# A change to a kernel

A Trainium2 kernel in raw Bass. Each change is traced through the code before it is run; then its result is given, and at the end why.

## The inputs

The reference program's inputs, by name, type and shape:

~~~text
x: float32 [1, 256, 256]
ctx_1024: float32 [1, 4096, 256]
fside_BxSxS2_0: float32 [1, 256, 4096]
mask_BxSxS2_ik1: int32 [1, 256, 4096]
mask_Bx1xS2_bf1: bool [1, 1, 4096]
L0_xattn_wq_k: float32 [256, 256]
L0_xattn_wq_b: float32 [256]
L0_xattn_wk_k: float32 [256, 256]
L0_xattn_wk_b: float32 [256]
L0_xattn_wv_k: float32 [256, 256]
L0_xattn_wv_b: float32 [256]
L0_xattn_wo_k: float32 [256, 256]
L0_xattn_wo_b: float32 [256]
L0_attn_Wq: float32 [256, 256]
L0_attn_Wk: float32 [256, 256]
L0_attn_Wv: float32 [256, 256]
L0_attn_Wo: float32 [256, 256]
L0_ffn_router_w: float32 [256, 8]
L0_ffn_router_b: float32 [8]
L0_ffn_expert_w: float32 [8, 256, 256]
L0_ffn_expert_b: float32 [8, 256]
L1_xattn_wq_kernel: float32 [256, 256]
L1_xattn_wq_bias: float32 [256]
L1_xattn_wk_kernel: float32 [256, 256]
L1_xattn_wk_bias: float32 [256]
L1_xattn_wv_kernel: float32 [256, 256]
L1_xattn_wv_bias: float32 [256]
L1_xattn_wo_kernel: float32 [256, 256]
L1_xattn_wo_bias: float32 [256]
L1_attn_g: float32 [1, 1, 256]
L1_attn_b: float32 [1, 1, 256]
L1_attn_w_qkv: float32 [256, 3072]
L1_attn_w_out: float32 [1024, 256]
L1_attn_b_out: float32 [256]
L1_ffn_Wg: float32 [8, 256]
L1_ffn_W1: float32 [8, 512, 256]
L1_ffn_W2: float32 [8, 256, 512]
L1_ffn_W3: float32 [8, 512, 256]
L2_xattn_Wk: float32 [256, 256]
L2_xattn_bk: float32 [256]
L2_xattn_Wv: float32 [256, 256]
L2_xattn_bv: float32 [256]
L2_xattn_Wq: float32 [256, 256]
L2_xattn_bq: float32 [256]
L2_xattn_Wo: float32 [256, 256]
L2_xattn_bo: float32 [256]
L2_attn_W1: float32 [256, 256]
L2_attn_b1: float32 [256]
L2_attn_W2: float32 [256, 256]
L2_attn_b2: float32 [256]
L2_attn_W3: float32 [256, 256]
L2_attn_b3: float32 [256]
L2_attn_W4: float32 [256, 256]
L2_attn_b4: float32 [256]
L2_ffn_Wg: float32 [8, 256, 256]
L2_ffn_Wu: float32 [8, 256, 256]
L2_ffn_Wd: float32 [8, 256, 256]
L2_ffn_Wr: float32 [256, 8]
L2_ffn_temperature: float32 [1]
L3_xattn_Wq: float32 [256, 256]
L3_xattn_bq: float32 [256]
L3_xattn_Wk: float32 [256, 256]
L3_xattn_bk: float32 [256]
L3_xattn_Wv: float32 [256, 256]
L3_xattn_bv: float32 [256]
L3_xattn_Wo: float32 [256, 256]
L3_xattn_bo: float32 [256]
L3_attn_gamma: float32 [256]
L3_attn_beta: float32 [256]
L3_attn_Wg: float32 [256, 256]
L3_attn_bg: float32 [256]
L3_attn_Wc: float32 [256, 256]
L3_attn_bc: float32 [256]
L3_ffn_w1: float32 [256, 1024]
L3_ffn_b1: float32 [1024]
L3_ffn_w2: float32 [1024, 256]
L3_ffn_b2: float32 [256]
~~~

## The kernel

This version passes the check below. Parts that the changes do not touch are left out, as marked.

~~~python
import math
from contextlib import ExitStack
import concourse.bass as bass
from concourse import mybir
F32 = mybir.dt.float32
BF16 = mybir.dt.bfloat16
I32 = mybir.dt.int32
U32 = mybir.dt.uint32
U8 = mybir.dt.uint8
ALU = mybir.AluOpType
ACT = mybir.ActivationFunctionType
AX = mybir.AxisListType
P = 128
D = 256
NT = 256
QT = NT // P
CT = D // P
KEYS = 4096
KT = KEYS // P
H = 16
HD = D // H
LAYERS = 4
CHUNK = 512
NCHUNK = KEYS // CHUNK
GROUP = 4
NGROUP = KT // GROUP
# ... lines 27 to 33 stand in the diff
E = 8
EPS = 1e-5
PARTS_BESIDE = [3, 2, 2]
PAIRS = [(k, q) for k, n in enumerate(PARTS_BESIDE) for q in range(n)]
R_MAX = 96
R_MASK = R_MAX + 3
ROW_AT = [HD * i for i in range(6)] + [R_MASK + 1]
# ... lines 41 to 44 left out
class Sems:
    def __init__(self, nc, ctx, prefix):
        self.nc, self.prefix, self.made = nc, prefix, {}
        ctx.callback(self.clear)
# ... lines 49 to 56 left out
class Chain:
    def __init__(self, eng, sem):
        self.eng, self.sem, self.n = eng, sem, 0
    def __call__(self, ins):
        self.n += 1
        ins.then_inc(self.sem, 1)
        self.eng.wait_ge(self.sem, self.n)
def wait_apart(eng, sem, value, least):
    value = value if isinstance(value, int) else eng.to_reg(value)
    eng.wait_ge(sem, least)
    eng.wait_ge(sem, value)
class Count:
    def __init__(self):
        self.n = 0
# ... lines 71 to 75 left out
def norm_dve(c, dve, S, src, dst, n=0):
    for t in range(QT):
        dve.bn_stats(c.stats[:, t, :], src[:, t, :]).then_inc(S("norm_stats"), 1)
# ... lines 79 to 82 left out
    dve.tensor_scalar(c.var[:, :], c.moments[:, :, 1], EPS, None, ALU.add).then_inc(S("norm_var"), 1)
    dve.wait_ge(S("norm_rstd"), n + 1)
    for t in range(QT):
        dve.tensor_scalar(dst[:, t, :], src[:, t, :], c.moments[:, t, 0:1], c.rstd[:, t:t + 1],
                          ALU.subtract, ALU.mult).then_inc(S("norm_done"), 1)
def norm_pool(c, pool, S, n=0):
    pool.wait_ge(S("norm_var"), n + 1)
    pool.tensor_tensor(c.rstd[:, :], c.var[:, :], c.minus_half[:, :], ALU.pow).then_inc(S("norm_rstd"), 1)
def turn_pe(c, pe, S, src, bank, name):
    for ct in range(CT):
        for t in range(QT):
            ins = pe.transpose(c.ps[:, bank, ct * NT + t * P:ct * NT + (t + 1) * P],
                               src[:, t, ct * P:(ct + 1) * P], c.ident[:, :])
    ins.then_inc(S(name), 1)
def keep_warm(c, pe, n, bank=7):
    for _ in range(n):
        pe.matmul(c.ps[:, bank, :], c.identb[:, :], c.idle[:, :], start=True, stop=True)
def by_tokens_pe(c, pe, out, srcT, w, bias, n_ct=CT):
    for t in range(QT):
        if bias is not None:
            pe.matmul(out[t], c.ones[0:1, 0:P], bias, start=True, stop=False)
        for ct in range(n_ct):
            ins = pe.matmul(out[t], srcT[:, ct, t * P:(t + 1) * P], w[:, ct, :],
                            start=(ct == 0 and bias is None), stop=(ct == n_ct - 1))
    return ins
def add_stream_dve(c, dve, S, bank):
# ... lines 109 to 308 stand in the diff
        self.kop = ctx.enter_context(c.nc.sbuf_tensor("kop", [P, UNROLL, KEYS], BF16))
        self.vraw = ctx.enter_context(c.nc.sbuf_tensor("vraw", [P, UNROLL, KT * HD], F32))
        self.S = Sems(c.nc, ctx, "ops")
    def load_piece(self, eng, l, h, piece):
        u = h % UNROLL
        if piece < len(PAIRS):
            at = ROW_AT[piece]
# ... lines 316 to 320 left out
    def load(self, eng, l, h):
        for piece in range(len(PAIRS) + 1):
            self.load_piece(eng, l, h, piece)
    def load_first(self, eng, l):
        for h in range(UNROLL):
            self.load(eng, l, h)
    def load_q(self, eng, sem, heads):
# ... lines 328 to 333 stand in the diff
        S = Sems(nc, ctx, f"q{l}")
        sb = lambda name, shape, dt: ctx.enter_context(nc.sbuf_tensor(f"{name}_q{l}", shape, dt))
        qf = sb("qf", [P, CT * NT], F32)
        rest = sb("qrest", [P, 2, CT * NT], F32)
        qp = sb("qp", [P, 3, CT * NT], BF16)
        raw8 = sb("raw8", [1, KEYS], U8) if l == KEYED else None
        neg_row = sb("neg_row", [1, KEYS], BF16) if l == KEYED else None
        block = ctx.enter_context(nc.Block())
        @block.vector
        def _(dve):
            norm_dve(c, dve, S, c.x, c.xn)
            dve.memset(c.qop[96:P, :, :], 0.0).then_inc(S("qop_set"), 1)
            link = Chain(dve, S("q_step"))
            dve.wait_ge(S("q_scaled"), CT)
# ... lines 348 to 350 left out
            dve.tensor_tensor(qp[:, 2, :], rest[:, 0, :], qp[:, 1, :], ALU.subtract).then_inc(S("q_split"), 1)
        @block.gpsimd
        def _(pool):
            norm_pool(c, pool, S)
            if l == KEYED:
                pool.wait_ge(S("keymask_loaded"), 16)
                pool.wait_ge(S("norm_rstd"), 1)
                pool.tensor_scalar(neg_row[:, :], raw8[:, :], -1.0, -NEG, ALU.add, ALU.mult).then_inc(S("neg_made"), 1)
        @block.tensor
        def _(pe):
            keep_warm(c, pe, NORM_FILL)
            pe.wait_ge(S("norm_done"), QT)
            turn_pe(c, pe, S, c.xn, 0, "x_turned")
            pe.wait_ge(S("xT_ready"), 1)
            for mt in range(CT):
# ... lines 366 to 368 left out
                ins.then_inc(S("q_psum"), 1)
        @block.scalar
        def _(act):
            act.wait_ge(S("x_turned"), 1)
            act.activation(c.xT[:, :, :], c.ps[:, 0, :].rearrange("p (t n) -> p t n", t=CT), ACT.Copy)\
               .then_inc(S("xT_ready"), 1)
            for mt in range(CT):
                act.wait_ge(S("q_psum"), mt + 1)
                act.activation(qf[:, mt * NT:(mt + 1) * NT], c.ps[:, 1 + mt, 0:NT], ACT.Identity,
                               bias=c.bq[:, l, mt:mt + 1], scale=Q_SCALE).then_inc(S("q_scaled"), 1)
        @block.sync
        def _(sp):
            if l == KEYED:
                sp.dma_start(raw8[:, :], c.a["mask_keys"]).then_inc(S("keymask_loaded"), 16)
            sp.wait_ge(S("q_split"), 1)
            for part in range(3):
                sp.dma_start(c.qparts.rearrange("(s t e) h q -> s (e h) t q", s=3, t=CT)[part, :, :, :],
                             qp[:, part, :].rearrange("p (t q) -> p t q", t=CT)).then_inc(S("q_stored"), 16)
            sp.wait_ge(S("q_stored"), 48)
            sp.wait_ge(S("qop_set"), 1)
            c.ops.load_q(sp, c.ops.S("q_first"), slice(0, UNROLL))
            if l == KEYED:
                sp.dma_start(c.qop[R_MASK:R_MASK + 1, :, :], c.ops.kop[R_MAX:R_MAX + 1, 0, :]
                             .rearrange("o (h q) -> o h q", h=H)).then_inc(S("mask_placed"), 16)
# ... lines 393 to 397 left out
def attend(c, l, by_query, weighted, load_next=None):
    nc = c.nc
    SC = QT * NCHUNK
    W = 2 if weighted else 4
    NP = 2 * W
    AHEAD = 30 if weighted else 24
# ... lines 404 to 407 left out
    ops, kop, qop, vraw = c.ops, c.ops.kop, c.qop, c.ops.vraw
    with ExitStack() as ctx:
        S = Sems(nc, ctx, f"att{l}")
        sb = lambda name, shape, dt: ctx.enter_context(nc.sbuf_tensor(f"{name}_a{l}", shape, dt))
# ... lines 412 to 422 left out
        block = ctx.enter_context(nc.Block())
# ... lines 424 to 446 left out
        def _(pe):
            slots = Count()
            def loaded(h):
# ... lines 450 to 700 left out
        S = Sems(nc, ctx, f"o{l}")
        block = ctx.enter_context(nc.Block())
        @block.tensor
        def _(pe):
            turn_pe(c, pe, S, c.att, 0, "att_turned")
            pe.wait_ge(S("attT_ready"), 1)
            by_tokens_pe(c, pe, [c.ps[:, 1, t * D:(t + 1) * D] for t in range(QT)], c.xT, c.wo[:, :, :],
                         None).then_inc(S("out_psum"), 1)
        @block.scalar
        def _(act):
            act.wait_ge(S("att_turned"), 1)
            act.activation(c.xT[:, :, :], c.ps[:, 0, :].rearrange("p (t n) -> p t n", t=CT), ACT.Copy)\
               .then_inc(S("attT_ready"), 1)
        @block.vector
        def _(dve):
            dve.wait_ge(S("out_psum"), 1)
            add_stream_dve(c, dve, S, 1)
def turn_act(c, act, S, bank=0, n=0):
# ... lines 719 to 723 left out
def by_channels_pe(c, pe, out, w, srcT, bias=None, n_ct=CT):
    if bias is not None:
        pe.matmul(out, bias, c.ones[0:1, 0:NT], start=True, stop=False)
    for ct in range(n_ct):
        ins = pe.matmul(out, w(ct), srcT[:, ct, :], start=(ct == 0 and bias is None), stop=(ct == n_ct - 1))
# ... lines 729 to 732 left out
    def __init__(self, c, ctx):
        self.c = c
        self.S = Sems(c.nc, ctx, "taylor_w")
        sb = lambda name, shape: ctx.enter_context(c.nc.sbuf_tensor(f"t_{name}", shape, F32))
        self.wq = sb("wq", [P, CT, 4 * P])
        self.wk = sb("wk", [P, CT, 4 * P])
        self.wv = sb("wv", [P, CT, D])
        self.wo = sb("wo", [P, CT, D])
    def load(self, sp):
        for tile, name in ((self.wq, "q"), (self.wk, "k"), (self.wv, "v"), (self.wo, "o")):
            sp.dma_start(tile[:, :, :], tiles(self.c.a[f"t_w{name}"])).then_inc(self.S(name), 16)
# ... lines 744 to 747 left out
        S = Sems(nc, ctx, "taylor")
        sb = lambda name, shape, dt: ctx.enter_context(nc.sbuf_tensor(f"t_{name}", shape, dt))
        wq, wk, wv, wo = weights.wq, weights.wk, weights.wv, weights.wo
# ... lines 751 to 757 left out
        block = ctx.enter_context(nc.Block())
        @block.sync
        def _(sp):
            c.ops.load_first(sp, 1)
        @block.gpsimd
        def _(pool):
            norm_pool(c, pool, S)
            pool.memset(vop[:, :, :, HD:32], 0.0).then_inc(S("vop_zero"), 1)
            pool.wait_ge(S("vop_zero"), 1)
            pool.memset(vop[:, :, :, HD:HD + 1], 1.0).then_inc(S("vop_ones"), 1)
# ... lines 768 to 877 left out
    def __init__(self, c, ctx):
        self.c = c
        self.S = Sems(c.nc, ctx, "first_w")
        sb = lambda name, shape: ctx.enter_context(c.nc.sbuf_tensor(f"f_{name}", shape, F32))
        self.router = sb("router", [P, CT, E])
        self.router_b = sb("router_b", [P, E])
        self.bias = sb("bias", [E, D])
        self.w = sb("w", [P, E, CT, D])
    def load(self, sp):
        a = self.c.a
        sp.dma_start(self.router[:, :, :], tiles(a["f_router"])).then_inc(self.S("router"), 16)
        sp.dma_start(self.router_b[:, :], a["f_router_b"].to_broadcast((P, E))).then_inc(self.S("router_b"), 16)
        sp.dma_start(self.bias[:, :], a["f_bias"]).then_inc(self.S("bias"), 16)
        for e in range(E):
            sp.dma_start(self.w[:, e, :, :], tiles(a["f_w"][e, :, :])).then_inc(self.S(f"expert{e}"), 16)
# ... lines 893 to 896 left out
        S = Sems(nc, ctx, "first")
        sb = lambda name, shape, dt: ctx.enter_context(nc.sbuf_tensor(f"f_{name}", shape, dt))
# ... lines 899 to 909 left out
        block = ctx.enter_context(nc.Block())
        @block.gpsimd
        def _(pool):
            norm_pool(c, pool, S)
# ... lines 914 to 993 left out
def turn_scaled_act(c, act, S, gb, bank=0):
    act.wait_ge(S("turned"), 1)
    act.wait_ge(S("scales"), 16)
    for ct in range(CT):
# ... lines 998 to 1011 left out
        S = Sems(nc, ctx, "frames")
        sb = lambda name, shape, dt: ctx.enter_context(nc.sbuf_tensor(f"m_{name}", shape, dt))
# ... lines 1014 to 1020 left out
        mask = sb("mask", [P, 3 * P], F32)
# ... lines 1022 to 1030 left out
        block = ctx.enter_context(nc.Block())
        cols = [slice(0, P), slice(P, 3 * P)]
# ... lines 1033 to 1286 left out
    def __init__(self, c, ctx):
        self.c = c
        self.S = Sems(c.nc, ctx, "choose")
        sb = lambda name, shape, dt: ctx.enter_context(c.nc.sbuf_tensor(f"e_{name}", shape, dt))
        self.router = sb("router", [P, CT, E], F32)
        self.w1 = sb("w1", [P, E, CT, self.HIDDEN], F32)
    def load_group(self, sp, n, w, g, name):
        src = self.c.a[f"e_w{n}"].rearrange("e (t p) n -> p (e t) n", p=P)
# ... lines 1295 to 1303 left out
    w1, S = weights.w1, weights.S
# ... lines 1305 to 1312 left out
        sb = lambda name, shape, dt: ctx.enter_context(nc.sbuf_tensor(f"e_{name}", shape, dt))
# ... lines 1314 to 1339 left out
        block = ctx.enter_context(nc.Block())
        @block.sync
        def _(sp):
            for g in range(G):
                weights.load_group(sp, 3, w3, g, "up")
            for g in range(G):
                weights.load_group(sp, 2, w2, g, "down")
# ... lines 1347 to 1487 left out
        self.S = Sems(c.nc, ctx, "plain_w")
        sb = lambda name, shape: ctx.enter_context(c.nc.sbuf_tensor(f"s_{name}", shape, F32))
        self.w = sb("w", [P, 4, CT, D])
        self.bqk = sb("bqk", [P, 2, CT])
        self.bv = sb("bv", [P, D])
        self.bo = sb("bo", [P, D])
    def load(self, sp):
        a = self.c.a
        sp.dma_start(self.bqk[:, :, :], a["s_bqk"]).then_inc(self.S("bqk"), 16)
        sp.dma_start(self.bv[:, :], a["s_bv"].to_broadcast((P, D))).then_inc(self.S("bv"), 16)
        sp.dma_start(self.bo[:, :], a["s_bo"].to_broadcast((P, D))).then_inc(self.S("bias_loaded"), 16)
        for k in range(4):
            sp.dma_start(self.w[:, k, :, :], tiles(a["s_w"][k, :, :])).then_inc(self.S("weights"), 16)
def plain_attention(c, weights):
    nc = c.nc
    SCALE = D ** -0.5
    with ExitStack() as ctx:
        S = Sems(nc, ctx, "plain")
        sb = lambda name, shape, dt: ctx.enter_context(nc.sbuf_tensor(f"s_{name}", shape, dt))
        w = weights.w
        bq = sb("bq", [P, CT], F32)
# ... lines 1509 to 1517 left out
        block = ctx.enter_context(nc.Block())
        @block.sync
        def _(sp):
            c.ops.load_first(sp, 3)
# ... lines 1522 to 1525 left out
            pool.tensor_scalar(bq[:, :], weights.bqk[:, 0, :], SCALE, None, ALU.mult).then_inc(S("bias_scaled"), 1)
# ... lines 1527 to 1606 left out
        self.S = Sems(c.nc, ctx, "zone_w")
        sb = lambda name, shape: ctx.enter_context(c.nc.sbuf_tensor(f"z_{name}", shape, F32))
# ... lines 1609 to 1613 left out
    def load(self, sp):
        sp.dma_start(self.router[:, :, :], tiles(self.c.a["z_router"])).then_inc(self.S("router"), 16)
        sp.dma_start(self.temp[:, :], self.c.a["z_temp"].to_broadcast((P, 1))).then_inc(self.S("router"), 16)
        load_experts(self.c, sp, self.S, "z", self.w1, self.w3, self.w2)
# ... lines 1618 to 1623 left out
        S = Sems(nc, ctx, "zone")
        sb = lambda name, shape, dt: ctx.enter_context(nc.sbuf_tensor(f"z_{name}", shape, dt))
# ... lines 1626 to 1630 left out
        picked, second, share = te("picked"), te("second"), te("share")
# ... lines 1632 to 1638 left out
        block = ctx.enter_context(nc.Block())
        @block.gpsimd
        def _(pool):
            norm_pool(c, pool, S)
# ... lines 1643 to 1703 left out
class LastWeights:
# ... lines 1705 to 1707 left out
        self.S = Sems(c.nc, ctx, "last_w")
        sb = lambda name, shape: ctx.enter_context(c.nc.sbuf_tensor(name, shape, F32))
# ... lines 1710 to 1716 left out
    def load(self, sp):
        a, S = self.c.a, self.S
# ... lines 1719 to 1726 left out
def recurrence(c, weights):
    nc = c.nc
    with ExitStack() as ctx:
        S = Sems(nc, ctx, "gru")
        sb = lambda name, shape, dt: ctx.enter_context(nc.sbuf_tensor(f"r_{name}", shape, dt))
# ... lines 1732 to 1739 left out
        block = ctx.enter_context(nc.Block())
        @block.gpsimd
        def _(pool):
            pool.wait_ge(S("norm_var"), 2)
            pool.tensor_tensor(rstd[:, :, :], var[:, :, :], c.minus_half[:, :].unsqueeze(1).to_broadcast((P, 2, QT)), ALU.pow)\
                .then_inc(S("norm_rstd"), 1)
# ... lines 1746 to 1760 left out
        def _(act):
# ... lines 1762 to 1764 left out
            for ct in range(CT):
                act.activation(c.xT[:, ct, :], c.ps[:, 0, ct * NT:(ct + 1) * NT], ACT.Identity,
                               scale=weights.r_gb[:, 0, ct:ct + 1], bias=weights.r_gb[:, 1, ct:ct + 1])\
                   .then_inc(S("xT_ready"), 1)
            act.wait_ge(weights.S("gate_bias"), 16)
            for m in range(CT):
                act.wait_ge(S("z_psum"), m + 1)
                act.activation(z[:, m, :], c.ps[:, 1 + m, 0:NT], ACT.Sigmoid,
                               bias=weights.r_bias[:, 0, m:m + 1]).then_inc(S("z_ready"), 1)
# ... lines 1774 to 1808 left out
def feed_forward(c, weights):
    nc = c.nc
    HT = weights.HIDDEN // P
    with ExitStack() as ctx:
        S = Sems(nc, ctx, "ffn")
        sb = lambda name, shape, dt: ctx.enter_context(nc.sbuf_tensor(f"g_{name}", shape, dt))
# ... lines 1815 to 1817 left out
        block = ctx.enter_context(nc.Block())
        @block.gpsimd
        def _(pool):
            norm_pool(c, pool, S)
            pool.wait_ge(weights.S("b2"), 16)
            pool.wait_ge(S("norm_done"), QT)
            pool.tensor_tensor(c.x[:, :, :], c.x[:, :, :], weights.b2[:, :].unsqueeze(1).to_broadcast((P, QT, D)), ALU.add)\
                .then_inc(S("bias_added"), 1)
        @block.tensor
        def _(pe):
            keep_warm(c, pe, NORM_FILL)
            pe.wait_ge(S("norm_done"), QT)
            turn_pe(c, pe, S, c.xn, 0, "turned")
            pe.wait_ge(S("xT_ready"), 1)
# ... lines 1832 to 1841 left out
        def _(act):
            act.activation(warm[:, :], c.ones[:, 0:1], ACT.Gelu).then_inc(S("table"), 1)
# ... lines 1844 to 1850 left out
        def _(dve):
            norm_dve(c, dve, S, c.x, c.xn)
            dve.wait_ge(S("out_psum"), 1)
            dve.wait_ge(S("bias_added"), 1)
            add_stream_dve(c, dve, S, 7)
def program(nc, a, out, steps=None):
    ctx = ExitStack()
    with ctx:
        c = Core()
        c.nc, c.a = nc, a
        sb = lambda name, shape, dt: ctx.enter_context(nc.sbuf_tensor(name, shape, dt))
        c.ps = ctx.enter_context(nc.psum_tensor("ps", [P, 8, 512], F32))
        c.x = sb("x", [P, QT, D], F32)
        c.xn = sb("xn", [P, QT, D], F32)
        c.xT = sb("xT", [P, CT, NT], F32)
        c.att = sb("att", [P, QT, D], F32)
        c.bq = sb("bq", [P, LAYERS, CT], F32)
        c.bo = sb("bo", [P, D], F32)
        c.wq = sb("wq", [P, CT, D], F32)
        c.wo = sb("wo", [P, CT, D], F32)
        c.ident = sb("ident", [P, P], F32)
        c.identb = sb("identb", [P, P], BF16)
        c.fold = sb("fold", [P, 32], F32)
        c.idle = sb("idle", [P, CHUNK], BF16)
        c.ones = sb("ones", [P, NT], F32)
        c.minus_half = sb("minus_half", [P, QT], F32)
        c.tri = sb("tri", [P, 3 * P], F32)
        c.den16 = sb("den16", [P, 32], F32)
        c.count8 = sb("count8", [P, E], F32)
        c.count8_i = sb("count8_i", [P, E], I32)
        c.stats = sb("stats", [P, QT, 6], F32)
        c.moments = sb("moments", [P, QT, 2], F32)
        c.var = sb("var", [P, QT], F32)
        c.rstd = sb("rstd", [P, QT], F32)
        c.kparts = nc.dram_tensor("kparts", (LAYERS, 3, D, KEYS), BF16).ap()
# ... lines 1886 to 1905 stand in the diff
        with ExitStack() as beside:
            weights = ChosenExperts(c, beside)
            frames(c, weights.load_first)
            experts_choose(c, weights)
        with ExitStack() as beside:
            for_plain, for_zone = PlainWeights(c, beside), ZoneWeights(c, beside)
            def load_next(sp):
# ... lines 1913 to 1923 left out
def cross(c, l, by_query, weighted, load_next=None):
    with c.nc.sbuf_tensor(f"qop{l}", [P, H, NT], BF16) as c.qop:
        queries(c, l)
        attend(c, l, by_query, weighted, load_next)
    project_out(c, l)
def store(c, out):
    nc = c.nc
    with ExitStack() as ctx:
        S = Sems(nc, ctx, "end")
        block = ctx.enter_context(nc.Block())
        @block.sync
        def _(sp):
            sp.dma_start(out.rearrange("(t p) d -> p t d", p=P), c.x[:, :, :]).then_inc(S("stored"), 16)
            sp.wait_ge(S("stored"), 16)
# ... lines 1938 to 1949 left out
def lay_out(inputs, np):
    i = {k: np.asarray(v) for k, v in inputs.items()}
    stack = lambda names, turn=(): np.ascontiguousarray(
        np.stack([i[n].T if n in turn else i[n] for n in names]))
    names = {"q": ["L0_xattn_wq_k", "L1_xattn_wq_kernel", "L2_xattn_Wq", "L3_xattn_Wq"],
             "k": ["L0_xattn_wk_k", "L1_xattn_wk_kernel", "L2_xattn_Wk", "L3_xattn_Wk"],
             "v": ["L0_xattn_wv_k", "L1_xattn_wv_kernel", "L2_xattn_Wv", "L3_xattn_Wv"],
             "o": ["L0_xattn_wo_k", "L1_xattn_wo_kernel", "L2_xattn_Wo", "L3_xattn_Wo"]}
    bias = {w: [f"L0_xattn_w{w}_b", f"L1_xattn_w{w}_bias", f"L2_xattn_b{w}", f"L3_xattn_b{w}"] for w in "qkvo"}
# ... lines 1959 to 1965 stand in the diff
    out["gT"] = np.ascontiguousarray(i["fside_BxSxS2_0"][0].T)
    out["mask"] = i["mask_BxSxS2_ik1"][0]
    out["maskT"] = np.ascontiguousarray(i["mask_BxSxS2_ik1"][0].T)
    out["mask_keys"] = np.ascontiguousarray(i["mask_Bx1xS2_bf1"][0]).view(np.uint8)
    for w in "qk":
# ... lines 1971 to 1997 left out
    bq = np.stack([turned_heads(i[n]) for n in bias["q"]])
# ... lines 1999 to 2001 left out
~~~

## The check

Each version is built for the chip and then run in the instruction-level simulator with its race detector on. The run must end, and the outputs must be finite and agree with the reference within bounds. A version can fail by a data race, a semaphore race, a deadlock, NaN or inf, wrong values, a read of memory that it has not written, or a refusal by the build. The simulator fills memory that was never written with NaN and refuses most reads of bytes that still belong to an earlier tile.

## Change 1, to the kernel above

~~~diff
--- before.py
+++ after.py
@@ -27,7 +27,6 @@
 UNROLL = 4
 Q_SCALE = float(HD) ** -0.5
 KEYED = 2
-PRIMED = 1
 NORM_FILL, FOLD_FILL, TOP_FILL = 16, 6, 28
 SOFTMAX_FILL, SCAN_FILL = 12, 12
 NEG = -(2.0 ** 100)
@@ -109,200 +108,6 @@
     dve.tensor_tensor(c.x[:, :, :], c.ps[:, bank, :].rearrange("p (t d) -> p t d", t=QT), c.x[:, :, :],
                       ALU.add).then_inc(S("x_added"), 1)
     dve.wait_ge(S("x_added"), 1)
-def constants(c):
-    nc = c.nc
-    with ExitStack() as ctx:
-        S = Sems(nc, ctx, "const")
-        block = ctx.enter_context(nc.Block())
-        @block.sync
-        def _(sp):
-            sp.dma_start(c.x[:, :, :], c.a["x"].rearrange("(t p) d -> p t d", p=P)).then_inc(S("loaded"), 16)
-            sp.dma_start(c.bq[:, :, :], c.a["bq4"]).then_inc(S("bias_loaded"), 16)
-            sp.dma_start(c.wq[:, :, :], c.a["wq4"][0, :, :].rearrange("(t p) n -> p t n", p=P)).then_inc(S("loaded"), 16)
-            sp.wait_ge(S("loaded"), 32)
-        @block.vector
-        def _(dve):
-            dve.wait_ge(S("bias_loaded"), 16)
-            dve.tensor_scalar(c.bq[:, :, :], c.bq[:, :, :], Q_SCALE, None, ALU.mult).then_inc(S("bias_scaled"), 1)
-        @block.gpsimd
-        def _(pool):
-            for k, (tile, value) in enumerate([(c.ident, 0.0), (c.identb, 0.0), (c.idle, 0.0), (c.fold, 0.0), (c.ones, 1.0),
-                                               (c.minus_half, -0.5), (c.tri, 0.5), (c.den16, 0.0)]):
-                pool.memset(tile[:, :], value).then_inc(S("filled"), 1)
-            pool.wait_ge(S("filled"), 8)
-            for tile in (c.ident, c.identb):
-                pool.affine_select(out=tile[:, :], in_=tile[:, :], compare_op=ALU.not_equal, fill=1.0, base=0,
-                                   pattern=[[-1, P]], channel_multiplier=1).then_inc(S("placed"), 1)
-            for g in range(4):
-                pool.affine_select(out=c.fold[:, :], in_=c.fold[:, :], compare_op=ALU.not_equal, fill=1.0,
-                                   base=-32 * g, pattern=[[-1, 32]], channel_multiplier=1).then_inc(S("placed"), 1)
-                pool.wait_ge(S("placed"), 3 + g)
-            for at in (0, 2 * P):
-                pool.affine_select(out=c.tri[:, at:at + P], in_=c.tri[:, at:at + P], compare_op=ALU.is_ge, fill=0.0,
-                                   base=0, pattern=[[1, P]], channel_multiplier=-1).then_inc(S("placed"), 1)
-            pool.memset(c.den16[:, HD:HD + 1], 1.0).then_inc(S("placed"), 1)
-            pool.iota(c.count8_i[:, :], pattern=[[1, E]], base=0, channel_multiplier=0).then_inc(S("placed"), 1)
-            pool.wait_ge(S("placed"), 10)
-            pool.tensor_copy(c.count8[:, :], c.count8_i[:, :]).then_inc(S("placed"), 1)
-            pool.wait_ge(S("placed"), 11)
-def project_context(c):
-    nc = c.nc
-    NK = CT * NCHUNK
-    VB = 8
-    NV = KT // VB
-    PIECE = KEYS // LAYERS
-    PIECES = 2 * QT
-    with ExitStack() as ctx:
-        S = Sems(nc, ctx, "kv")
-        sb = lambda name, shape, dt: ctx.enter_context(nc.sbuf_tensor(name, shape, dt))
-        ctxT = sb("ctxT", [P, CT, KEYS], F32)
-        wk = sb("wk", [P, CT, D], F32)
-        wv = sb("wv", [P, CT, D], F32)
-        bk = sb("bk", [P, CT], F32)
-        bv = sb("bv", [P, D], F32)
-        kp = sb("kp", [P, 4, 3, CHUNK], BF16)
-        rest = sb("rest", [P, 2, CHUNK], F32)
-        vst = sb("vst", [P, 2, H, VB, HD], F32)
-        raw = sb("raw", [P, 2, PIECE], I32)
-        block = ctx.enter_context(nc.Block())
-        ctx_v = c.a["ctxT"].rearrange("(t p) k -> p t k", p=P)
-        vout = c.vals.rearrange("l p (h k e) -> l p h k e", h=H, k=KT)
-        def mask_piece(l, i):
-            raw_i = raw[:, i % 2, :]
-            if i < QT:
-                cols = bass.ds(PIECE * l, PIECE)
-                return c.a["mask"][i * P:(i + 1) * P, cols], raw_i, c.neg_q[:, i, cols]
-            n = PIECE // NT
-            tiles_k = bass.ds(QT * n * l + n * (i - QT), n)
-            return (c.a["maskT"].rearrange("(k p) q -> p k q", p=P)[:, tiles_k, :],
-                    raw_i.rearrange("p (k q) -> p k q", q=NT), c.neg_k[:, tiles_k, :])
-        @block.sync
-        def _(sp):
-            for j in range(NCHUNK):
-                sp.dma_start(ctxT[:, :, j * CHUNK:(j + 1) * CHUNK], ctx_v[:, :, j * CHUNK:(j + 1) * CHUNK])\
-                  .then_inc(S(f"ctx_loaded{j}"), 16)
-            for n in range(4):
-                sp.sem_inc(S(f"k_stored{n}"), 16)
-            for n in range(2):
-                sp.sem_inc(S(f"v_stored{n}"), 16)
-            def load_mask(l, i):
-                sp.wait_ge(S("mask_made"), PIECES * l + i + 1)
-                src, dst, _ = mask_piece(l, i)
-                sp.dma_start(dst, src).then_inc(S(f"mask_loaded{i % 2}"), 16)
-            for l in range(LAYERS):
-                for n in range(NK):
-                    if n in (NK // 2, NK // 2 + 1):
-                        load_mask(l, n - NK // 2)
-                    sp.wait_ge(S("k_split"), NK * l + n + 1 + PRIMED)
-                    sp.dma_start(c.kparts[l, :, (n // NCHUNK) * P:(n // NCHUNK + 1) * P,
-                                          (n % NCHUNK) * CHUNK:(n % NCHUNK + 1) * CHUNK]
-                                 .rearrange("s p k -> p s k"), kp[:, n % 4, :, :]).then_inc(S(f"k_stored{n % 4}"), 16)
-                    if l >= 2:
-                        for i in range(2):
-                            c.ops.load_piece(sp, 0, 2 * (l - 2) + n // (NK // 2), 2 * (n % (NK // 2)) + i)
-                for n in range(NV):
-                    sp.wait_ge(S("v_staged"), KT * l + VB * (n + 1) + PRIMED)
-                    if n < PIECES - 2:
-                        load_mask(l, n + 2)
-                    sp.dma_start(vout[l, :, :, n * VB:(n + 1) * VB, :], vst[:, n % 2, :, :, :])\
-                      .then_inc(S(f"v_stored{n % 2}"), 16)
-                g_share = slice(KT // LAYERS * l, KT // LAYERS * (l + 1))
-                sp.dma_start(c.gT[:, g_share, :], c.a["gT"].rearrange("(k p) q -> p k q", p=P)[:, g_share, :])\
-                  .then_inc(S("g_loaded"), 16)
-                if l == 1:
-                    for n in range(4):
-                        sp.wait_ge(S(f"k_stored{n}"), 16 * (NK // 4) + 16)
-                    for n in range(2):
-                        sp.wait_ge(S(f"v_stored{n}"), 16 * (NV // 2) + 16)
-                    sp.wait_ge(S("kop_ones"), 1)
-            for n in range(4):
-                sp.wait_ge(S(f"k_stored{n}"), 16 * (NK // 4) * LAYERS + 16)
-            for n in range(2):
-                sp.wait_ge(S(f"v_stored{n}"), 16 * (NV // 2) * LAYERS + 16)
-            sp.wait_ge(S("g_loaded"), 16 * LAYERS)
-        @block.tensor
-        def _(pe):
-            pe.sem_inc(S("k_psum"), PRIMED)
-            with pe.Fori(0, LAYERS) as l:
-                pe.wait_ge(S("wk_loaded"), 32 * l + 32)
-                for n in range(NK):
-                    mt, j = n // NCHUNK, n % NCHUNK
-                    if mt == 0:
-                        pe.wait_ge(S(f"ctx_loaded{j}"), 16)
-                    pe.wait_ge(S("k_rest"), NK * l + n + 1)
-                    for ct in range(CT):
-                        ins = pe.matmul(c.ps[:, n % 2, :], wk[:, ct, mt * P:(mt + 1) * P],
-                                        ctxT[:, ct, j * CHUNK:(j + 1) * CHUNK], start=(ct == 0), stop=(ct == CT - 1))
-                    ins.then_inc(S("k_psum"), 1)
-                pe.wait_ge(S("wv_loaded"), 32 * l + 32)
-                for k in range(KT):
-                    if k >= 2:
-                        pe.wait_ge(S("v_staged"), KT * l + k - 1 + PRIMED)
-                    for ct in range(CT):
-                        ins = pe.matmul(c.ps[:, 2 + k % 2, 0:D], ctxT[:, ct, k * P:(k + 1) * P], wv[:, ct, :],
-                                        start=(ct == 0), stop=(ct == CT - 1))
-                    ins.then_inc(S("v_psum"), 1)
-        @block.scalar
-        def _(act):
-            def second(l, n):
-                act.wait_ge(S("k_rest"), NK * l + n + 3)
-                act.activation(kp[:, n % 4, 1, :], rest[:, n % 2, :], ACT.Copy).then_inc(S("k_second"), 1)
-            with act.Fori(0, LAYERS) as l:
-                act.wait_ge(S("k_psum"), NK * l + PRIMED)
-                act.wait_ge(S("k_rest"), NK * l + 2)
-                act.dma_start(wk[:, :, :], c.a["wk4"][bass.ds(l, 1), :, :].rearrange("o (t p) n -> p (o t) n", p=P))\
-                   .then_inc(S("wk_loaded"), 16)
-                act.dma_start(bk[:, :], c.a["bk4"][bass.ds(l, 1), :, :].rearrange("o p t -> (o p) t"))\
-                   .then_inc(S("wk_loaded"), 16)
-                act.wait_ge(S("v_staged"), KT * l + PRIMED)
-                act.dma_start(wv[:, :, :], c.a["wv4"][bass.ds(l, 1), :, :].rearrange("o (t p) n -> p (o t) n", p=P))\
-                   .then_inc(S("wv_loaded"), 16)
-                act.dma_start(bv[:, :], c.a["bv4"][bass.ds(l, 1), :].to_broadcast((P, D))).then_inc(S("wv_loaded"), 16)
-                act.wait_ge(S("wk_loaded"), 32 * l + 32)
-                for n in range(NK):
-                    act.wait_ge(S("k_psum"), NK * l + n + 1 + PRIMED)
-                    act.wait_ge(S(f"k_stored{n % 4}"), 16 * (NK // 4) * l + 16 * (n // 4) + 16)
-                    act.activation(kp[:, n % 4, 0, :], c.ps[:, n % 2, :], ACT.Identity,
-                                   bias=bk[:, n // NCHUNK:n // NCHUNK + 1]).then_inc(S("k_first"), 1)
-                    if n > 0:
-                        second(l, n - 1)
-                second(l, NK - 1)
-        @block.vector
-        def _(dve):
-            dve.sem_inc(S("k_rest"), 2)
-            dve.sem_inc(S("v_staged"), PRIMED)
-            dve.sem_inc(S("mask_made"), 2)
-            with dve.Fori(0, LAYERS) as l:
-                dve.wait_ge(S("wk_loaded"), 32 * l + 32)
-                for n in range(NK):
-                    dve.wait_ge(S("k_first"), NK * l + n + 1)
-                    dve.wait_ge(S("k_split"), NK * l + max(n - 1, 0) + PRIMED)
-                    dve.scalar_tensor_tensor(out=rest[:, n % 2, :], in0=c.ps[:, n % 2, :],
-                                             scalar=bk[:, n // NCHUNK:n // NCHUNK + 1], in1=kp[:, n % 4, 0, :],
-                                             op0=ALU.add, op1=ALU.subtract).then_inc(S("k_rest"), 1)
-                dve.wait_ge(S("wv_loaded"), 32 * l + 32)
-                for k in range(KT):
-                    dve.wait_ge(S("v_psum"), KT * l + k + 1)
-                    if k % VB == 0:
-                        dve.wait_ge(S(f"v_stored{(k // VB) % 2}"), 16 * (NV // 2) * l + 16 * (k // VB // 2) + 16)
-                    dve.tensor_tensor(vst[:, (k // VB) % 2, :, k % VB, :],
-                                      c.ps[:, 2 + k % 2, 0:D].rearrange("p (h e) -> p h e", h=H),
-                                      bv[:, :].rearrange("p (h e) -> p h e", h=H), ALU.add).then_inc(S("v_staged"), 1)
-                    if k % VB == VB - 1:
-                        i = k // VB
-                        dve.wait_ge(S(f"mask_loaded{i % 2}"), 16 * (PIECES // 2) * l + 16 * (i // 2 + 1))
-                        _, src, dst = mask_piece(l, i)
-                        dve.tensor_scalar(dst, src, -1.0, -NEG, ALU.add, ALU.mult).then_inc(S("mask_made"), 1)
-        @block.gpsimd
-        def _(pool):
-            pool.sem_inc(S("k_split"), PRIMED)
-            pool.memset(c.ops.kop[96:P, :, :], 1.0).then_inc(S("kop_ones"), 1)
-            pool.wait_ge(S("kop_ones"), 1)
-            with pool.Fori(0, LAYERS) as l:
-                for n in range(NK):
-                    pool.wait_ge(S("k_second"), NK * l + n + 1)
-                    pool.tensor_tensor(kp[:, n % 4, 2, :], rest[:, n % 2, :], kp[:, n % 4, 1, :], ALU.subtract)\
-                        .then_inc(S("k_split"), 1)
 class Operands:
     def __init__(self, c, ctx):
         self.c = c
@@ -328,6 +133,284 @@
         for rows, at in Q_BESIDE:
             eng.dma_start(self.c.qop[at:at + rows.stop - rows.start, heads, :], self.c.qparts[rows, heads, :])\
                .then_inc(sem, 16)
+class QueryParts:
+    def __init__(self, c, l, qf, rest, qp):
+        self.c, self.l, self.qf, self.rest, self.qp = c, l, qf, rest, qp
+    def project(self, pe, S, banks):
+        c = self.c
+        for mt in range(CT):
+            for ct in range(CT):
+                ins = pe.matmul(c.ps[:, banks[mt], 0:NT], c.wq[:, ct, mt * P:(mt + 1) * P], c.xT[:, ct, :],
+                                start=(ct == 0), stop=(ct == CT - 1))
+            ins.then_inc(S("q_psum"), 1)
+    def scale(self, act, S, banks):
+        c = self.c
+        for mt in range(CT):
+            act.wait_ge(S("q_psum"), mt + 1)
+            act.activation(self.qf[:, mt * NT:(mt + 1) * NT], c.ps[:, banks[mt], 0:NT], ACT.Identity,
+                           bias=c.bq[:, self.l, mt:mt + 1], scale=Q_SCALE).then_inc(S("q_scaled"), 1)
+    def split(self, dve, S):
+        link = Chain(dve, S("q_step"))
+        qf, rest, qp = self.qf, self.rest, self.qp
+        dve.wait_ge(S("q_scaled"), CT)
+        link(dve.tensor_copy(qp[:, 0, :], qf[:, :]))
+        link(dve.tensor_tensor(rest[:, :], qf[:, :], qp[:, 0, :], ALU.subtract))
+        link(dve.tensor_copy(qp[:, 1, :], rest[:, :]))
+        dve.tensor_tensor(qp[:, 2, :], rest[:, :], qp[:, 1, :], ALU.subtract).then_inc(S("q_split"), 1)
+    def store(self, sp, S):
+        sp.wait_ge(S("q_split"), 1)
+        for part in range(3):
+            sp.dma_start(self.c.qparts.rearrange("(s t e) h q -> s (e h) t q", s=3, t=CT)[part, :, :, :],
+                         self.qp[:, part, :].rearrange("p (t q) -> p t q", t=CT)).then_inc(S("q_stored"), 16)
+    def load(self, sp, S):
+        sp.wait_ge(S("q_stored"), 48)
+        self.c.ops.load_q(sp, self.c.ops.S("q_first"), slice(0, UNROLL))
+        self.c.ops.load_q(sp, self.c.ops.S("q_rest"), slice(UNROLL, H))
+def project_context(c):
+    nc = c.nc
+    NK = CT * NCHUNK
+    VB = 8
+    NV = KT // VB
+    PIECE = KEYS // LAYERS
+    PIECES = 2 * QT
+    SLOTS, RESTS = 5, 2
+    EARLY = 4
+    K_BANKS, V_BANKS = (0, 1, 4, 5), (2, 3, 6, 7)
+    X_BANK, Q_BANKS = 2, (3, 6)
+    units = [(l, n) for l in range(LAYERS) for n in range(NK)]
+    stored_by = lambda slot, u: 16 * len([i for i in range(u) if i % SLOTS == slot])
+    with ExitStack() as ctx:
+        S = Sems(nc, ctx, "kv")
+        sb = lambda name, shape, dt: ctx.enter_context(nc.sbuf_tensor(name, shape, dt))
+        ctxT = sb("ctxT", [P, CT, KEYS], F32)
+        wk = sb("wk", [P, CT, D], F32)
+        wv = sb("wv", [P, CT, D], F32)
+        bk = sb("bk", [P, LAYERS, CT], F32)
+        bv = sb("bv", [P, 2, D], F32)
+        kp = sb("kp", [P, SLOTS, 3, CHUNK], BF16)
+        rest = sb("rest", [P, RESTS, CHUNK], F32)
+        vst = sb("vst", [P, 2, H, VB, HD], F32)
+        raw = sb("raw", [P, PIECE], I32)
+        q = QueryParts(c, 0, c.gT[:, KT - 4:KT - 2, :].rearrange("p k q -> p (k q)"),
+                       c.gT[:, KT - 2:KT, :].rearrange("p k q -> p (k q)"),
+                       c.neg_k[:, KT - 6:KT, :].rearrange("p (s t) q -> p s (t q)", s=3))
+        block = ctx.enter_context(nc.Block())
+        ctx_v = c.a["ctxT"].rearrange("(t p) k -> p t k", p=P)
+        vout = c.vals.rearrange("l p (h k e) -> l p h k e", h=H, k=KT)
+        def mask_piece(l, i):
+            raw_i = raw[:, :]
+            if i < QT:
+                cols = slice(PIECE * l, PIECE * (l + 1))
+                return c.a["mask"][i * P:(i + 1) * P, cols], raw_i, c.neg_q[:, i, cols]
+            n = PIECE // NT
+            first = QT * n * l + n * (i - QT)
+            tiles_k = slice(first, first + n)
+            return (c.a["maskT"].rearrange("(k p) q -> p k q", p=P)[:, tiles_k, :],
+                    raw_i.rearrange("p (k q) -> p k q", q=NT), c.neg_k[:, tiles_k, :])
+        @block.sync
+        def _(sp):
+            def load_ctx(j):
+                sp.dma_start(ctxT[:, :, j * CHUNK:(j + 1) * CHUNK], ctx_v[:, :, j * CHUNK:(j + 1) * CHUNK])\
+                  .then_inc(S(f"ctx_loaded{j}"), 16)
+            load_ctx(0)
+            sp.dma_start(c.x[:, :, :], c.a["x"].rearrange("(t p) d -> p t d", p=P)).then_inc(S("x_loaded"), 16)
+            sp.dma_start(c.bq[:, :, :], c.a["bq4"]).then_inc(S("bias_loaded"), 16)
+            sp.dma_start(c.wq[:, :, :], c.a["wq4"][0, :, :].rearrange("(t p) n -> p t n", p=P)).then_inc(S("wq_loaded"), 16)
+            for j in range(1, NCHUNK):
+                load_ctx(j)
+            for l in range(LAYERS):
+                for n in range(NK):
+                    u = NK * l + n
+                    sp.wait_ge(S("k_split"), u + 1)
+                    sp.dma_start(c.kparts[l, :, (n // NCHUNK) * P:(n // NCHUNK + 1) * P,
+                                          (n % NCHUNK) * CHUNK:(n % NCHUNK + 1) * CHUNK]
+                                 .rearrange("s p k -> p s k"), kp[:, u % SLOTS, :, :]).then_inc(S(f"k_stored{u % SLOTS}"), 16)
+                    if u == EARLY:
+                        q.store(sp, S)
+                    if u == 2 * EARLY:
+                        sp.wait_ge(S("qop_set"), 1)
+                        q.load(sp, S)
+                    if l >= 2:
+                        for i in range(2):
+                            c.ops.load_piece(sp, 0, 2 * (l - 2) + n // (NK // 2), 2 * (n % (NK // 2)) + i)
+                for n in range(NV):
+                    b = NV * l + n
+                    sp.wait_ge(S("v_staged"), KT * l + VB * (n + 1))
+                    sp.dma_start(vout[l, :, :, n * VB:(n + 1) * VB, :], vst[:, b % 2, :, :, :])\
+                      .then_inc(S(f"v_stored{b % 2}"), 16)
+                if l == 1:
+                    for slot in range(SLOTS):
+                        sp.wait_ge(S(f"k_stored{slot}"), stored_by(slot, NK))
+                    for i in range(2):
+                        sp.wait_ge(S(f"v_stored{i}"), 16 * (NV // 2))
+                    sp.wait_ge(S("kop_ones"), UNROLL)
+            for slot in range(SLOTS):
+                sp.wait_ge(S(f"k_stored{slot}"), stored_by(slot, NK * LAYERS))
+            for i in range(2):
+                sp.wait_ge(S(f"v_stored{i}"), 16 * (NV // 2) * LAYERS)
+            sp.wait_ge(S("g_loaded"), 16 * LAYERS)
+        @block.tensor
+        def _(pe):
+            def key_unit(l, n):
+                u, mt, j = NK * l + n, n // NCHUNK, n % NCHUNK
+                if n == 0:
+                    pe.wait_ge(S("wk_loaded"), 16 * (l + 1))
+                if l == 0 and mt == 0:
+                    pe.wait_ge(S(f"ctx_loaded{j}"), 16)
+                if u >= 4:
+                    pe.wait_ge(S("k_rest"), u - 3)
+                for ct in range(CT):
+                    ins = pe.matmul(c.ps[:, K_BANKS[u % 4], :], wk[:, ct, mt * P:(mt + 1) * P],
+                                    ctxT[:, ct, j * CHUNK:(j + 1) * CHUNK], start=(ct == 0), stop=(ct == CT - 1))
+                ins.then_inc(S("k_psum"), 1)
+            def value_unit(l, k):
+                v = KT * l + k
+                if k == 0:
+                    pe.wait_ge(S("wv_loaded"), 16 * (l + 1))
+                if v >= 4:
+                    pe.wait_ge(S("v_staged"), v - 3)
+                for ct in range(CT):
+                    ins = pe.matmul(c.ps[:, V_BANKS[v % 4], 0:D], ctxT[:, ct, k * P:(k + 1) * P], wv[:, ct, :],
+                                    start=(ct == 0), stop=(ct == CT - 1))
+                ins.then_inc(S("v_psum"), 1)
+            for l in range(LAYERS):
+                for n in range(NK):
+                    if NK * l + n == EARLY:
+                        pe.wait_ge(S("filled"), 2)
+                        pe.wait_ge(S("placed"), 2)
+                        pe.wait_ge(S("norm_done"), QT)
+                        turn_pe(c, pe, S, c.xn, X_BANK, "x_turned")
+                        pe.wait_ge(S("xT_ready"), 1)
+                        pe.wait_ge(S("wq_loaded"), 16)
+                        q.project(pe, S, Q_BANKS)
+                    key_unit(l, n)
+                if l == 0:
+                    pe.wait_ge(S("q_scaled"), CT)
+                for k in range(KT):
+                    value_unit(l, k)
+        @block.scalar
+        def _(act):
+            def load_wk(l):
+                act.dma_start(wk[:, :, :], c.a["wk4"][l, :, :].rearrange("(t p) n -> p t n", p=P))\
+                   .then_inc(S("wk_loaded"), 16)
+            def first(u):
+                l, n = units[u]
+                act.wait_ge(S("k_psum"), u + 1)
+                if u >= SLOTS:
+                    act.wait_ge(S(f"k_stored{u % SLOTS}"), 16 * (u // SLOTS))
+                act.activation(kp[:, u % SLOTS, 0, :], c.ps[:, K_BANKS[u % 4], :], ACT.Identity,
+                               bias=bk[:, l, n // NCHUNK:n // NCHUNK + 1]).then_inc(S("k_first"), 1)
+            def second(u):
+                act.wait_ge(S("k_rest"), u + 1)
+                act.activation(kp[:, u % SLOTS, 1, :], rest[:, u % RESTS, :], ACT.Copy).then_inc(S("k_second"), 1)
+            load_wk(0)
+            act.dma_start(bk[:, :, :], c.a["bk4"]).then_inc(S("bk_loaded"), 16)
+            act.wait_ge(S("bk_loaded"), 16)
+            for u, (l, n) in enumerate(units):
+                if u == EARLY:
+                    act.wait_ge(S("x_turned"), 1)
+                    act.activation(c.xT[:, :, :], c.ps[:, X_BANK, :].rearrange("p (t n) -> p t n", t=CT), ACT.Copy)\
+                       .then_inc(S("xT_ready"), 1)
+                    act.wait_ge(S("bias_scaled"), 1)
+                    q.scale(act, S, Q_BANKS)
+                if n == 2:
+                    if l > 0:
+                        act.wait_ge(S("v_psum"), KT * l)
+                    if l > 1:
+                        act.wait_ge(S("v_staged"), KT * (l - 1))
+                    act.dma_start(wv[:, :, :], c.a["wv4"][l, :, :].rearrange("(t p) n -> p t n", p=P))\
+                       .then_inc(S("wv_loaded"), 16)
+                    act.dma_start(bv[:, l % 2, :], c.a["bv4"][l:l + 1, :].to_broadcast((P, D))).then_inc(S("bv_loaded"), 16)
+                first(u)
+                if u > 0:
+                    second(u - 1)
+                if n == NK - 1:
+                    if l + 1 < LAYERS:
+                        load_wk(l + 1)
+                    else:
+                        second(u)
+                    for i in range(PIECES):
+                        piece = PIECES * l + i
+                        if piece >= 1:
+                            act.wait_ge(S("mask_made"), piece)
+                        src, dst, _ = mask_piece(l, i)
+                        act.dma_start(dst, src).then_inc(S("mask_loaded"), 16)
+                        if i == 0:
+                            g_share = slice(KT // LAYERS * l, KT // LAYERS * (l + 1))
+                            act.dma_start(c.gT[:, g_share, :], c.a["gT"].rearrange("(k p) q -> p k q", p=P)[:, g_share, :])\
+                               .then_inc(S("g_loaded"), 16)
+        @block.vector
+        def _(dve):
+            dve.memset(c.qop[96:P, :, :], 0.0).then_inc(S("qop_set"), 1)
+            dve.wait_ge(S("bias_loaded"), 16)
+            dve.tensor_scalar(c.bq[:, :, :], c.bq[:, :, :], Q_SCALE, None, ALU.mult).then_inc(S("bias_scaled"), 1)
+            dve.wait_ge(S("x_loaded"), 16)
+            norm_dve(c, dve, S, c.x, c.xn)
+            dve.wait_ge(S("bk_loaded"), 16)
+            for l in range(LAYERS):
+                for n in range(NK):
+                    u = NK * l + n
+                    if u == EARLY:
+                        q.split(dve, S)
+                    dve.wait_ge(S("k_first"), u + 1)
+                    if u >= RESTS:
+                        dve.wait_ge(S("k_split"), u - RESTS + 1)
+                    dve.scalar_tensor_tensor(out=rest[:, u % RESTS, :], in0=c.ps[:, K_BANKS[u % 4], :],
+                                             scalar=bk[:, l, n // NCHUNK:n // NCHUNK + 1], in1=kp[:, u % SLOTS, 0, :],
+                                             op0=ALU.add, op1=ALU.subtract).then_inc(S("k_rest"), 1)
+                dve.wait_ge(S("bv_loaded"), 16 * (l + 1))
+                for k in range(KT):
+                    v, b = KT * l + k, NV * l + k // VB
+                    dve.wait_ge(S("v_psum"), v + 1)
+                    if k % VB == 0 and b >= 2:
+                        dve.wait_ge(S(f"v_stored{b % 2}"), 16 * (b // 2))
+                    dve.tensor_tensor(vst[:, b % 2, :, k % VB, :],
+                                      c.ps[:, V_BANKS[v % 4], 0:D].rearrange("p (h e) -> p h e", h=H),
+                                      bv[:, l % 2, :].rearrange("p (h e) -> p h e", h=H), ALU.add).then_inc(S("v_staged"), 1)
+                    if k % VB == VB - 1:
+                        i = k // VB
+                        dve.wait_ge(S("mask_loaded"), 16 * (PIECES * l + i + 1))
+                        _, src, dst = mask_piece(l, i)
+                        dve.tensor_scalar(dst, src, -1.0, -NEG, ALU.add, ALU.mult).then_inc(S("mask_made"), 1)
+        @block.gpsimd
+        def _(pool):
+            pool.memset(c.minus_half[:, :], -0.5).then_inc(S("half_filled"), 1)
+            for tile in (c.ident, c.identb):
+                pool.memset(tile[:, :], 0.0).then_inc(S("filled"), 1)
+            pool.wait_ge(S("filled"), 2)
+            for tile in (c.ident, c.identb):
+                pool.affine_select(out=tile[:, :], in_=tile[:, :], compare_op=ALU.not_equal, fill=1.0, base=0,
+                                   pattern=[[-1, P]], channel_multiplier=1).then_inc(S("placed"), 1)
+            pool.wait_ge(S("half_filled"), 1)
+            norm_pool(c, pool, S)
+            def third(u):
+                pool.wait_ge(S("k_second"), u + 1)
+                pool.tensor_tensor(kp[:, u % SLOTS, 2, :], rest[:, u % RESTS, :], kp[:, u % SLOTS, 1, :], ALU.subtract)\
+                    .then_inc(S("k_split"), 1)
+            for l in range(LAYERS):
+                for n in range(NK):
+                    third(NK * l + n)
+                if l == 0:
+                    fill_constants(c, pool, S)
+                    for u in range(UNROLL):
+                        pool.memset(c.ops.kop[96:P, u, :], 1.0).then_inc(S("kop_ones"), 1)
+                    pool.wait_ge(S("kop_ones"), UNROLL)
+def fill_constants(c, pool, S):
+    for tile, value in ((c.idle, 0.0), (c.fold, 0.0), (c.ones, 1.0), (c.tri, 0.5), (c.den16, 0.0)):
+        pool.memset(tile[:, :], value).then_inc(S("later_filled"), 1)
+    pool.wait_ge(S("later_filled"), 5)
+    for g in range(4):
+        pool.affine_select(out=c.fold[:, :], in_=c.fold[:, :], compare_op=ALU.not_equal, fill=1.0,
+                           base=-32 * g, pattern=[[-1, 32]], channel_multiplier=1).then_inc(S("later_placed"), 1)
+        pool.wait_ge(S("later_placed"), g + 1)
+    for at in (0, 2 * P):
+        pool.affine_select(out=c.tri[:, at:at + P], in_=c.tri[:, at:at + P], compare_op=ALU.is_ge, fill=0.0,
+                           base=0, pattern=[[1, P]], channel_multiplier=-1).then_inc(S("later_placed"), 1)
+    pool.memset(c.den16[:, HD:HD + 1], 1.0).then_inc(S("later_placed"), 1)
+    pool.iota(c.count8_i[:, :], pattern=[[1, E]], base=0, channel_multiplier=0).then_inc(S("later_placed"), 1)
+    pool.wait_ge(S("later_placed"), 8)
+    pool.tensor_copy(c.count8[:, :], c.count8_i[:, :]).then_inc(S("later_placed"), 1)
+    pool.wait_ge(S("later_placed"), 9)
 def queries(c, l):
     nc = c.nc
     with ExitStack() as ctx:
@@ -1886,20 +1969,20 @@
         c.qparts = nc.dram_tensor("qparts", (3 * HD, H, NT), BF16).ap()
         c.vals = nc.dram_tensor("vals", (LAYERS, P, KT * D), F32).ap()
         c.ops = Operands(c, ctx)
-        constants(c)
         steps = 12 if steps is None else steps
         with ExitStack() as masks:
             sb = lambda name, shape, dt: masks.enter_context(nc.sbuf_tensor(name, shape, dt))
             c.neg_q = sb("neg_q", [P, QT, KEYS], BF16)
             c.neg_k = sb("neg_k", [P, KT, NT], BF16)
-            with nc.sbuf_tensor("gT", [P, KT, NT], F32) as c.gT:
+            with nc.sbuf_tensor("gT", [P, KT, NT], F32) as c.gT, nc.sbuf_tensor("qop0", [P, H, NT], BF16) as c.qop:
                 project_context(c)
                 with ExitStack() as beside:
                     for_taylor, for_expert = TaylorWeights(c, beside), FirstExpertWeights(c, beside)
                     def load_next(sp):
                         for_taylor.load(sp)
                         for_expert.load(sp)
-                    cross(c, 0, True, True, load_next)
+                    attend(c, 0, True, True, load_next)
+                    project_out(c, 0)
                     taylor(c, for_taylor)
                     first_expert(c, for_expert)
             cross(c, 1, True, False)
@@ -1959,7 +2042,7 @@
     out = {f"w{w}4": stack(n, turn=n[2:]) for w, n in names.items()}
     turned_heads = lambda a: np.ascontiguousarray(a.reshape(*a.shape[:-1], H, HD).swapaxes(-1, -2).reshape(a.shape))
     out["wq4"] = turned_heads(out["wq4"])
-    out["bk4"] = np.ascontiguousarray(stack(bias["k"]).reshape(LAYERS, CT, P).transpose(0, 2, 1))
+    out["bk4"] = np.ascontiguousarray(stack(bias["k"]).reshape(LAYERS, CT, P).transpose(2, 0, 1))
     out["bv4"] = stack(bias["v"])
     out["x"] = i["x"][0]
     out["ctxT"] = np.ascontiguousarray(i["ctx_1024"][0].T)
~~~

### Trace

1. Hunks in order.
- Constants: `PRIMED` goes.
- Second hunk: `constants` and the old `project_context` go, with their priming increments.
- Third hunk: adds `QueryParts`, a new unrolled `project_context` (5 `kp` slots, 2 `rest` slots, one `raw`, K banks 0,1,4,5, V banks 2,3,6,7, semaphores `k_*`, `v_*`, `mask_*`, `q_*`) and `fill_constants`.
- `program`: no `constants` call; `qop0` is opened beside `gT`; layer 0 calls `attend` and `project_out` directly.
- `lay_out`: `bk4` becomes [P, LAYERS, CT].

2. Sizes: KT = 32, NCHUNK = 8, NK = 16, VB = 8, NV = 4, PIECE = 1024, PIECES = 4, `units` has 64 entries. The new `bk` tile [P, 4, 2] matches `transpose(2, 0, 1)`. That closes the layout hunk.

3. Is there space? Bytes per partition:
- `project_context`: ctxT 32768, wk 2048, wv 2048, bk 32, bv 2048, kp 15360, rest 4096, vst 16384, raw 4096, making 78880.
- Outer tiles: neg_q 16384, neg_k 16384, gT 32768, qop 8192, making 73728.
- Operands: kop 32768 and vraw 8192, making 40960.
- Core tiles in the printed lines: 18104.

The total is 211672 against about 208 KiB, 212992, the usable size in the Trainium skill's page on SBUF. It leaves about 1,200 bytes, enough for rounding of the few small tiles. Allocations in left-out lines cannot be counted, so the printed lines give no refusal.

4. Do the borrowed query buffers collide? `qf` and `rest` of `QueryParts` lie in `gT` tiles 28 to 31, and `qp` in `neg_k` tiles 26 to 31. The `gT` share of tiles 24 to 31 is loaded at l = 3, after `act.wait_ge(S("mask_made"), piece)` with piece 12, which DVE raises after `q.split`. The mask piece for `neg_k` tiles 24 to 27 at l = 3 comes after `v_stored` waits whose stores SP issues after `q_stored` 48. Both orders hold.

5. Is the early query work ordered? Before unit 4, PE waits `filled` 2, `placed` 2 and `norm_done` 2, turns into bank 2, waits `xT_ready`, then projects into banks 3 and 6. DVE normalises before its K loop, and Pool runs `norm_pool` before `third(0)`. ACT runs the copy and `q.scale` before `first(4)`; DVE splits before unit 4. None needs `second(3)`. Value units reuse banks 2, 3 and 6 only after `q_scaled` 2. No cycle or overlap.

6. K loop, first trips. `first(0)` raises `k_first` to 1; DVE writes `rest` slot 0; `first(1)` runs, then `second(0)`, then `third(0)` raises `k_split` to 1 and SP stores slot 0. At u = 2 DVE waits `k_split` 1, so `rest` slot 0 is free. At u = 5 ACT waits `k_stored0` 16, which SP issues after `k_split` 1. At u = 7, DVE waits `k_split` 6, met by `second(5)` after `first(6)`. The loop runs on: `second` trails `first` by one unit.

7. Last unit of layer 0, u = 15. ACT runs `first(15)`, then `second(14)`. Next stands `if n == NK - 1:` and `if l + 1 < LAYERS: load_wk(l + 1)`, whose `else: second(u)` is taken only at l = 3. So `second(15)` is left to the trip u = 16, after `first(16)`, and ACT goes first into `for i in range(PIECES)`. `load_wk(1)` overwrites `wk` after `k_psum` 16, so its readers are finished. The question is whether the mask loop can end while `k_second` stands at 15.

8. ACT in that loop: i = 0 has piece 0 and no wait, and loads `raw`. i = 1 waits `mask_made` 1, i = 2 waits 2, i = 3 waits 3.

9. DVE meanwhile finishes its 16 K units: u = 15 waits `k_first` 16 and `k_split` 14, and `third(13)` has raised 14. It enters the values.
- k = 0 to 7, b = 0: no store wait. `wv` and `bv` were issued at n = 2. At k = 7 it waits `mask_loaded` 16 and raises `mask_made` to 1.
- k = 8 to 15, b = 1: still no store wait. `mask_loaded` 32 arrives because ACT passed i = 1; `mask_made` becomes 2.
- k = 16, b = 2: `if k % VB == 0 and b >= 2` holds, and DVE waits `v_stored0` for 16 * (2 // 2) = 16.

10. Who raises `v_stored0`? Only SP, by the store of b = 0. There is no priming: the old `sp.sem_inc(S(f"v_stored{n}"), 16)` went with its block, and the new test skips only b = 0 and 1. SP's program order places that store after the whole `for n in range(NK)` loop of layer 0, whose last trip is `sp.wait_ge(S("k_split"), u + 1)` with u = 15, thus `k_split` 16.

11. `k_split` 16 comes from `third(15)`, which waits `k_second` 16. `k_second` 16 comes from `second(15)`, which ACT reaches only after its mask loop, as step 7 shows. That loop stands at i = 3 on `mask_made` 3, raised by DVE after k = 23, and DVE stands at k = 16. The ring is: ACT waits for DVE, DVE for SP, SP for Pool, Pool for ACT. Does another increment break it? `mask_made` is raised only in the DVE value loop, `v_stored0` only by SP, `k_split` only in `third`, `k_second` only in `second`. None does.

12. Does timing matter? Each wait in the ring is a fixed count and each engine issues its own list in order. DVE cannot pass k = 16, and ACT cannot pass i = 3, on any schedule. PE stops too: value unit 20 waits `v_staged` 17 while DVE has staged 16.

13. Remaining places, briefly. `fill_constants` comes after `third(15)` and is not reached. The `kop` memset precedes the operand loads through `kop_ones` 4. Both new DVE value operands keep one PSUM input, within the limit of one that the Trainium skill's PSUM page gives.

14. Weighing: space is tight but fits on the printed lines, and no race appears before the stall. The ring in steps 7 to 11 is met in layer 0 on every schedule, so the expected failure is a deadlock at the end of layer 0's keys, with `k_second` at 15 and `mask_made` at 2.

Verdict before the run: it deadlocks (chance of passing: 3 in 100).

### Result

The version deadlocked.

~~~text
DeadlockException: Deadlock detected!
simulate(): machine quiescent with 55 timeline(s) still parked — deadlock:
  core 0 I-108: parked on SemWait { wait: SyncWait { sync_type: semaphore, id: 111, ant_name: Some("kv_k_split"), wait_mode: sem_ge_imm, wait_value: Some(16), wait_reg: None }, receive_overhead_ns: 0 }
  core 0 I-1373: parked on SemWait { wait: SyncWait { sync_type: semaphore, id: 123, ant_name: Some("kv_v_stored0"), wait_mode: sem_ge_imm, wait_value: Some(16), wait_reg: None }, receive_overhead_ns: 7 }
  core 0 I-1830: parked on SemWait { wait: SyncWait { sync_type: semaphore, id: 149, ant_name: Some("kv_k_second"), wait_mode: sem_ge_imm, wait_value: Some(16), wait_reg: None }, receive_overhead_ns: 35 }
[cut]
~~~

## Trying a fix

Steps 7 to 11 found this ring. The message, cut after three of 55 timelines, shows its waits for `kv_k_split` 16, `kv_v_stored0` 16 and `kv_k_second` 16. `second(15)` must precede ACT's mask loop; layers 1 and 2 have the same slip.

~~~diff
--- before.py
+++ after.py
@@ -323,11 +323,10 @@
                     act.dma_start(bv[:, l % 2, :], c.a["bv4"][l:l + 1, :].to_broadcast((P, D))).then_inc(S("bv_loaded"), 16)
                 first(u)
-                if u > 0:
+                if n > 0:
                     second(u - 1)
                 if n == NK - 1:
                     if l + 1 < LAYERS:
                         load_wk(l + 1)
-                    else:
-                        second(u)
+                    second(u)
                     for i in range(PIECES):
                         piece = PIECES * l + i
~~~

Each layer now ends with `second(u)` before its mask loop, and the `n > 0` test keeps `k_second` at one increment per unit, 64 in all. `second(15)` needs only `k_rest` 16, which DVE raises after `k_first` 16. Then `k_split` 16 lets SP store b = 0 and DVE pass k = 16. The slot waits also count through in later layers. The main risk is a fault after the stall that the ring hid, such as in `attend`, whose lines are mostly left out. Chance of passing: 85 in 100.

The patched version passed the check.

The run confirms that the two-line patch cures the ring and that nothing hidden behind it fails the check; the patched version was not run on a chip. "`second(15)` must precede ACT's mask loop" is too strong: before the i = 3 wait for `mask_made` 3 would do. In the patched order `load_wk(l + 1)` is still issued before `second(u)`, but the first mask load now also waits for the unit's `k_rest`. The other hunks were not tested alone.

## Why change 1 failed

The rule: an engine issues its list in order, so a half-finished unit may not stand behind a wait that other queues can meet only after that unit. The change broke it with `if l + 1 < LAYERS:`, whose `else` finishes the last unit in the last layer alone. The old ACT loop ended each layer's keys with `second(l, NK - 1)`, and its mask loads were issued by SP.

A chip would likely hang too (not run): the counts are fixed, and the Trainium skill's page on hangs names an unsatisfiable set of semaphore waits as a usual cause.

The trace in hindsight. The forecast was right. Step 7 decided it by finding `second(15)` behind the mask loop, and steps 8 to 11 closed the ring. The stop of the scalar queue at `mask_made` 3 is not in the printed lines, but the code gives it, and the pass of the patched version bears it out.

Step 6 is false in "At u = 7, DVE waits `k_split` 6, met by `second(5)` after `first(6)`". The wait of 6 is right, u - RESTS + 1, but `second` raises `k_second`; `k_split` 6 comes from Pool's `third(5)`, which follows `second(5)`.

Step 3's space total leaves out allocations in left-out lines; the simulated run shows that the build accepted the kernel.

To carry over. When a pipelined loop leaves its last unit's second half to the next outer trip, check that no wait placed between the two depends, through the other queues, on that unfinished half.
